# A change to a kernel

A Trainium2 kernel in raw Bass. Each change is traced through the code before it is run; then its result is given, and at the end why.

## The inputs

From the reference program:

~~~python
kernel_name = 'mk_sandwich_d2_jaxref_r8_47f64a'
~~~

The reference program's inputs, by name, type and shape:

~~~text
L0_attn_hidden_states: float32 [2, 512, 512]
L0_attn_w_qkv: float32 [512, 6144]
L0_attn_w_o: float32 [4096, 512]
L0_ffn_gate_w: float32 [1376, 512]
L0_ffn_up_w: float32 [1376, 512]
L0_ffn_down_w: float32 [512, 1376]
L0_ffn_gate_scale: float32 []
L0_ffn_up_scale: float32 []
L0_ffn_down_scale: float32 []
L1_attn_in_proj_w: float32 [18560, 512]
L1_attn_conv_w: float32 [10240, 1, 4]
L1_attn_conv_b: float32 [10240]
L1_attn_dt_bias: float32 [128]
L1_attn_D: float32 [128]
L1_attn_norm_w: float32 [8192]
L1_attn_out_proj_w: float32 [512, 8192]
L1_ffn_W: float32 [512, 512]
L1_ffn_b: float32 [512]
L1_ffn_A: float32 [64, 512]
L1_ffn_B: float32 [512, 64]
L1_ffn_gate_w: float32 [4, 512]
L1_ffn_gate_b: float32 [4]
~~~

## The kernel

This version passes the check below. Parts that the changes do not touch are left out, as marked.

~~~python
import math
from contextlib import ExitStack
import numpy as np
import concourse.bass as bass
from concourse import mybir
F32 = mybir.dt.float32
F32R = mybir.dt.float32r
BF16 = mybir.dt.bfloat16
ALU = mybir.AluOpType
ACT = mybir.ActivationFunctionType
ds = bass.ds
P = 128
BATCH, SEQ, HID = 2, 512, 512
TOK = BATCH * SEQ
TT = TOK // P
HT = HID // P
QT = SEQ // P
EPS = 1e-5
NH, NKV, HD = 32, 8, 128
GH = NH // NKV
SCALE = HD ** -0.5
INTER = 1376
FT = -(-INTER // P)
MH, MP, MN, MG, CHUNK = 128, 64, 128, 8, 128
# ... lines 25 to 43 left out
    def sem(self, name):
        self.sems.append(self.nc.alloc_semaphore(f"{self.prefix}_{name}"))
        return self.sems[-1]
# ... lines 47 to 50 left out
def mm3(pe, out, l_hi, l_lo, r_hi, r_lo, start, stop):
    pe.matmul(out, l_hi, r_hi, start=start, stop=False)
    pe.matmul(out, l_hi, r_lo, start=False, stop=False)
    return pe.matmul(out, l_lo, r_hi, start=False, stop=stop)
def f32(ap):
    return ap.bitcast(F32)
def norm_phase(nc, g, name, add=True, normalise=True, x_in=None, x_out=None):
    with ExitStack() as st:
# ... lines 59 to 80 left out
        HALF = TT // 2
        rounds = ([0] if add else []) + ([1] if normalise else [])
        with nc.Block() as block:
# ... lines 84 to 167 left out
            def _(act):
# ... lines 169 to 175 left out
                if normalise:
                    for t in range(TT + 2):
                        if t < TT:
                            if add:
                                act.wait_ge(x_done, t + 1)
                            normalised(len(rounds) - 1, 1, g.x, t, xn_done)
                        if t >= 2:
                            act.wait_ge(tr_done, t - 1)
# ... lines 184 to 195 stand in the diff
        wo_raw = [p.sb(f"wo_raw{i}", [P, HID]) for i in range(RING)]
        wo_hi = p.sb("wo_hi", [P, GH, HID], F32R)
        wo_lo = p.sb("wo_lo", [P, GH, HID], F32R)
        q_hi = p.sb("q_hi", [P, GH, SEQ], F32R)
        q_lo = p.sb("q_lo", [P, GH, SEQ], F32R)
        k_hi = p.sb("k_hi", [P, BATCH, SEQ], F32R)
        k_lo = p.sb("k_lo", [P, BATCH, SEQ], F32R)
        val = p.sb("val", [P, BATCH, QT, HD])
        dist_sb = p.sb("dist", [P, SEQ])
        coef_sb = p.sb("coef", [P, GH])
        bias = p.sb("bias", [P, GH, SEQ])
        prob = p.sb("prob", [P, QT, SEQ])
        probT = p.sb("probT", [P, 2, QT, SEQ])
        row_min = p.sb("row_min", [P, QT])
        row_sum = p.sb("row_sum", [P, QT])
        rinv = p.sb("rinv", [P, QT])
        tick = p.sb("tick", [P, 1])
        att_hi = p.sb("att_hi", [P, BATCH, GH, SEQ], F32R)
        att_lo = p.sb("att_lo", [P, BATCH, GH, SEQ], F32R)
        ps_piece = [p.ps(f"piece{i}") for i in range(2)]
# ... lines 216 to 221 stand in the diff
        coef_loaded = p.sem("coef_loaded")
        wq_hi_done = p.sem("wq_hi_done")
        wq_lo_done = p.sem("wq_lo_done")
        wo_hi_done = p.sem("wo_hi_done")
        wo_lo_done = p.sem("wo_lo_done")
# ... lines 227 to 229 left out
        piece_done = p.sem("piece_done")
        piece_hi = p.sem("piece_hi")
        piece_free = p.sem("piece_free")
# ... lines 233 to 239 left out
        pt_act = p.sem("pt_act")
        o_done = p.sem("o_done")
        o_hi = p.sem("o_hi")
        o_lo = p.sem("o_lo")
# ... lines 244 to 264 stand in the diff
        def order(last):
            return [x for at in PLACES for x in pieces(*at, last)]
        NP = len(order(False))
        NH_P = sum(x[0][0] in "qk" for x in order(False))
        def piece_index(piece, last):
            return len(FIRST) + order(last).index(piece)
        def hi_index(piece, last):
            return len(FIRST) + [x for x in order(last) if x[0][0] in "qk"].index(piece)
        def ready(piece, last):
# ... lines 274 to 279 stand in the diff
            with engine.Fori(0, NKV - 1) as j:
                body(j, False)
            body(NKV - 1, True)
        with nc.Block() as block:
            @block.sync
            def _(sp):
                sp.dma_start(dist_sb[:, :], dist).then_inc(dist_loaded, 16)
                sp.dma_start(coef_sb[:, :], coef[0]).then_inc(coef_loaded, 16)
# ... lines 288 to 294 stand in the diff
                        sp.dma_start(wo_raw[h % RING][:, :], w_o[ds(j, 1), h].rearrange("a p n -> p (a n)"))\
                          .then_inc(wo_loaded[h % RING], 16)
                    if last:
                        return
                    sp.wait_ge(bias_done, j * GH + GH)
# ... lines 300 to 313 stand in the diff
                def head_bias(h):
                    pool.tensor_tensor(bias[:, h, :], dist_sb[:, :], coef_sb[:, h:h + 1].broadcast_to([P, SEQ]),
                                       ALU.mult).then_inc(bias_done, 1)
                def split_lo(k, n):
                    pool.tensor_tensor(wq_lo[:, n, :, :], wq_raw[k % RING][:, :, :], f32(wq_hi[:, n, :, :]),
                                       ALU.subtract).then_inc(wq_lo_done, 1)
                pool.sem_inc(wo_lo_done, AHEAD)
                for k, n in enumerate(SPLIT_ORDER):
# ... lines 322 to 325 left out
                for h in range(GH):
                    head_bias(h)
                def body(j, last):
                    for h in range(GH):
                        pool.wait_ge(wo_hi_done, j * GH + h + 1)
# ... lines 331 to 334 left out
                    for slot in range(GH, SLOTS):
                        for k, n in enumerate(SPLIT_ORDER):
                            if SPLIT_SLOT[n] == slot:
                                pool.wait_ge(wq_hi_done, j * NB + NB + k + 1)
                                split_lo(k, n)
                        if slot == GH:
                            pool.wait_ge(coef_loaded, j * 16 + 32)
                        pool.wait_ge(s_free, j * NS + s_index(slot, QT - 1) + 1 + AHEAD)
                        head_bias(slot - GH)
                iterations(pool, body)
            @block.scalar
            def _(act):
                def split_hi(k, n):
                    act.activation(wq_hi[:, n, :, :], wq_raw[k % RING][:, :, :], ACT.Copy).then_inc(wq_hi_done, 1)
                def piece_to_hi(piece, bank):
                    name, b = piece
# ... lines 351 to 362 stand in the diff
                            if piece[0][0] in "qk":
                                e = piece_index(piece, last)
                                act.wait_ge(piece_done, j * NP + e + 1)
                                piece_to_hi(piece, e % 2)
                    def exp_of(i, q):
                        nk = (q + 1) * P
                        act.wait_ge(s_free, j * NS + s_index(i, q) + 1 + AHEAD)
                        act.activation(prob[:, q, 0:nk], prob[:, q, 0:nk], ACT.Exp, bias=row_min[:, q:q + 1],
                                       scale=-1.0, accum_out=row_sum[:, q:q + 1]).then_inc(e_done, 1)
                    def turn(i):
                        s = s_index(i, QT - 1)
                        act.wait_ge(t_done, j * NS + s + 1 + AHEAD)
                        act.activation(probT[:, i % 2, 0:QT, (QT - 1) * P:QT * P],
                                       ps_t[s % 2][:, :].rearrange("p (k n) -> p k n", k=QT), ACT.Copy)\
                           .then_inc(pt_act, 1)
                    def out_hi(i):
                        act.wait_ge(o_done, j * SLOTS + i + 1)
                        act.activation(att_hi[:, i // GH, i % GH, :], ps_o[:, :], ACT.Copy).then_inc(o_hi, 1)
                    for i in range(SLOTS):
# ... lines 382 to 389 left out
                        if i >= 1:
                            out_hi(i - 1)
                        if i < GH:
                            act.wait_ge(wo_loaded[i % RING], j * (16 * GH // RING) + (i // RING + 1) * 16)
# ... lines 394 to 401 stand in the diff
                    out_hi(SLOTS - 1)
                    hi_of("tail", 1)
                iterations(act, body)
            @block.vector
            def _(dve):
                def piece_lo(piece, bank):
                    name, b = piece
                    h = 0 if name == "k" else int(name[1])
                    hi, lo = (k_hi[:, b % BATCH, :], k_lo[:, b % BATCH, :]) if name == "k" else \
                             (q_hi[:, h, :], q_lo[:, h, :])
                    dve.tensor_tensor(lo, ps_piece[bank][:, :], f32(hi), ALU.subtract).then_inc(piece_free, 1)
                for sem in (s_free, ticked, pt_dve, o_lo):
# ... lines 414 to 422 stand in the diff
                            name, b = piece
                            e = piece_index(piece, last)
# ... lines 425 to 434 stand in the diff
                                dve.tensor_tensor(acc, ps_piece[e % 2][:, :], acc, ALU.add).then_inc(piece_free, 1)
                    def score_bias(i, q):
                        s = s_index(i, q)
                        nk = (q + 1) * P
                        if q == 0 and i < GH:
                            dve.wait_ge(bias_done, j * GH + i + 1)
# ... lines 441 to 444 left out
                        dve.tensor_tensor_reduce(prob[:, q, 0:nk], ps_s[s % 2][:, 0:nk],
                                                 bias[:, i % GH, SEQ - nk:SEQ], -SCALE, 3e38, ALU.add, ALU.min,
# ... lines 447 to 461 left out
                    def out_lo(i):
                        dve.wait_ge(o_hi, j * SLOTS + i + 1)
                        dve.tensor_tensor(att_lo[:, i // GH, i % GH, :], ps_o[:, :],
                                          f32(att_hi[:, i // GH, i % GH, :]), ALU.subtract).then_inc(o_lo, 1)
# ... lines 466 to 478 left out
                    for q in range(QT - 1):
                        turn(SLOTS - 1, q)
                    take("tail", 0)
                    out_lo(SLOTS - 1)
                    take("tail", 1)
                    take("tail", 2)
                iterations(dve, body)
            @block.tensor
            def _(pe):
# ... lines 488 to 508 stand in the diff
                    def run(slot, place):
                        for piece in pieces(slot, place, last):
                            name, b = piece
                            e = piece_index(piece, last)
                            pe.wait_ge(piece_free, j * NP + e - 1)
                            bank = ps_piece[e % 2]
                            if name[0] != "o":
                                if b != 1:
                                    done = split_count(block_of(name)) + (NB if b == BATCH else 0)
                                    pe.wait_ge(wq_lo_done, j * NB + done)
                                project(piece, bank)
                            else:
                                if name == "o0" and b == 0:
                                    pe.wait_ge(wo_lo_done, j * GH + GH + AHEAD)
                                rows = slice(int(name[1]) * P, (int(name[1]) + 1) * P)
                                for h in range(GH):
                                    if name == "o0":
                                        pe.wait_ge(o_lo, j * SLOTS + b * GH + h + 1 + AHEAD)
                                    mm = mm3(pe, bank[:, :], att_hi[:, b, h, rows], att_lo[:, b, h, rows],
                                             wo_hi[:, h, :], wo_lo[:, h, :], h == 0, h == GH - 1)
                                mm.then_inc(piece_done, 1)
                    def scores(i, q):
# ... lines 531 to 533 left out
                        if q == 0:
                            pe.wait_ge(piece_free, j * NP + ready((f"q{h}", b), last))
                        pe.wait_ge(s_free, j * NS + max(s - 1, 0) + AHEAD)
                        rows = slice(q * P, (q + 1) * P)
                        mm3(pe, ps_s[s % 2][:, 0:nk], q_hi[:, h, rows], q_lo[:, h, rows],
                            k_hi[:, b, 0:nk], k_lo[:, b, 0:nk], True, True).then_inc(s_done, 1)
                    def turn(i, q):
                        s = s_index(i, q)
                        pe.wait_ge(n_done, j * NS + s + 1)
                        if q >= 2:
                            pe.wait_ge(pt_dve, j * (SLOTS * (QT - 1)) + i * (QT - 1) + q - 1 + AHEAD)
                        else:
                            pe.wait_ge(pt_dve, j * (SLOTS * (QT - 1)) + i * (QT - 1) + AHEAD)
                            pe.wait_ge(pt_act, j * SLOTS + i + AHEAD)
                        for k in range(q + 1):
                            mm = pe.transpose(ps_t[s % 2][:, k * P:(k + 1) * P], prob[:, q, k * P:(k + 1) * P],
                                        g.ident[:, :])
                        mm.then_inc(t_done, 1)
# ... lines 552 to 558 stand in the diff
                        for k in range(QT):
                            mm = pe.matmul(ps_o[:, k * P:SEQ], val[:, b, k, :], probT[:, i % 2, k, k * P:SEQ],
                                           start=k == 0, stop=k == QT - 1)
                        mm.then_inc(o_done, 1)
                    for i in range(SLOTS):
# ... lines 564 to 572 left out
                    for q in range(QT):
                        turn(SLOTS - 1, q)
                    run("tail", 0)
                    weighted_sum(SLOTS - 1)
                    run("tail", 1)
                    run("tail", 2)
                iterations(pe, body)
# ... lines 580 to 589 stand in the diff
    dist = np.where(rel >= 0, np.sqrt(np.maximum(rel, 0).astype(np.float32)), np.float32(1e30)).astype(np.float32)
    base = 2.0 ** (-8.0 / NH)
    slopes = (base ** np.arange(1, NH + 1, dtype=np.float32)).astype(np.float32)
    coef = np.broadcast_to((-slopes / SCALE).reshape(NKV, 1, GH), (NKV, P, GH)).astype(np.float32).copy()
    return dist, coef
def ffn_phase(nc, g, w_gate_up, w_down, scales):
    with ExitStack() as st:
# ... lines 597 to 625 left out
        with nc.Block() as block:
# ... lines 627 to 644 left out
            def _(act):
                act.wait_ge(scales_loaded, 48)
                for n in range(2):
                    act.wait_ge(w_loaded[n], 16)
                    act.activation(w_hi[n][:, :, :], w_raw[n], ACT.Copy).then_inc(w_hi_done[n], 1)
                for sem in (silu_done,):
                    act.sem_inc(sem, AHEAD)
                with act.Fori(0, FT) as i:
# ... lines 653 to 658 left out
                    act.activation(w_hi[0][:, :, :], w_raw[0], ACT.Copy).then_inc(w_hi_done[0], 1)
# ... lines 660 to 663 left out
                    for b in range(BATCH):
                        act.wait_ge(inter_done, i * BATCH + b + 1 + AHEAD)
                        act.activation(int_hi[:, ds(i, 1), b * SEQ:(b + 1) * SEQ].rearrange("p a n -> p (a n)"),
                                       inter[b], ACT.Copy).then_inc(int_hi_done, 1)
                    act.activation(w_hi[1][:, :, :], w_raw[1], ACT.Copy).then_inc(w_hi_done[1], 1)
# ... lines 669 to 711 left out
            def _(pe):
                with pe.Fori(0, FT) as i:
                    for n in range(2):
                        pe.wait_ge(w_lo_done[n], i + 1)
                        for b in range(BATCH):
                            pe.wait_ge([silu_done, inter_done][n], i * BATCH + AHEAD)
                            cols = slice(b * SEQ, (b + 1) * SEQ)
                            for c in range(HT):
                                mm = mm3(pe, banks[n][b][:, :], w_hi[n][:, c, :], w_lo[n][:, c, :],
                                         g.xnT_hi[:, c, cols], g.xnT_lo[:, c, cols], c == 0, c == HT - 1)
                            mm.then_inc(mm_done[n], 1)
                pe.wait_ge(int_lo_done, FT * BATCH + AHEAD)
                pe.wait_ge(down_lo_done, FT + AHEAD)
                for t in range(TT):
                    rows = slice(t * P, (t + 1) * P)
                    if t >= 2:
                        pe.wait_ge(out_free, t - 1)
                    for f in range(FT):
                        mm = mm3(pe, ps_out[t % 2][:, :], int_hi[:, f, rows], int_lo[:, f, rows], down_hi[:, f, :],
                                 down_lo[:, f, :], f == 0, f == FT - 1)
                    mm.then_inc(out_done, 1)
# ... lines 733 to 740 left out
def lora_phase(nc, g, w_main, w_a_gate, w_b, bias, gate_b):
    NA = MAXR + NR
    HALF = TT // 2
    with ExitStack() as st:
# ... lines 745 to 759 left out
        ps_t = p.ps("t")
# ... lines 761 to 775 left out
        with nc.Block() as block:
# ... lines 777 to 787 left out
            def _(act):
                act.wait_ge(loaded, 80)
                act.activation(a_hi[:, :, :], a_raw[:, :, :], ACT.Copy).then_inc(a_hi_done, 1)
                for c in range(HT):
                    act.activation(w_hi[:, c, :], w_raw[:, c, :], ACT.Copy).then_inc(w_hi_done, 1)
# ... lines 793 to 799 left out
            def _(dve):
# ... lines 801 to 823 left out
                dve.tensor_tensor(score[:, :, :], score[:, :, :], wide(0, NR), ALU.subtract).then_inc(shifted, 1)
# ... lines 825 to 849 left out
            def _(pe):
                pe.wait_ge(a_lo_done, 1)
                for i in range(2):
                    for t in range(HALF):
                        rows = slice((i * HALF + t) * P, (i * HALF + t + 1) * P)
                        for c in range(HT):
                            mm = mm3(pe, ps_a[i][:, t * NA:(t + 1) * NA], g.xnT_hi[:, c, rows], g.xnT_lo[:, c, rows],
                                     a_hi[:, c, :], a_lo[:, c, :], c == 0, c == HT - 1)
                    mm.then_inc(a_done, 1)
                pe.wait_ge(w_lo_done, HT)
                def main_product(t):
                    rows = slice(t * P, (t + 1) * P)
# ... lines 862 to 888 left out
BIG = 1e30
def mamba_steps_phase(nc, g, m, c_neg_a, c_tri, c_after, c_sel_r, c_sel_l, c_mask, w_dt, dt_bias):
    with ExitStack() as st:
# ... lines 892 to 916 left out
        v_done = p.sem("v_done")
# ... lines 918 to 927 left out
        HALF = TT // 2
# ... lines 929 to 932 left out
        with nc.Block() as block:
# ... lines 934 to 950 left out
            def _(act):
                act.wait_ge(loaded, 128)
                act.activation(w_hi[:, :, :], w_raw[:, :, :], ACT.Copy).then_inc(w_hi_done, 1)
                act.wait_ge(v_done, 2)
# ... lines 955 to 965 left out
            def _(dve):
# ... lines 967 to 975 left out
                for i in range(2):
                    dve.wait_ge(dt_done, i + 1)
                    dve.tensor_tensor(v[:, i * HALF:(i + 1) * HALF, :],
                                      ps_dt[i][:, :].rearrange("p (c n) -> p c n", c=HALF),
                                      bias_sb[:, :].rearrange("p (a n) -> p a n", a=1)
                                      .broadcast_to([P, HALF, MH]), ALU.add).then_inc(v_done, 1)
# ... lines 982 to 1006 left out
            def _(pe):
                pe.wait_ge(w_lo_done, 1)
                for t in range(TT):
# ... lines 1010 to 1013 left out
                    if t % HALF == HALF - 1:
                        mm.then_inc(dt_done, 1)
                pe.wait_ge(ones_set, 1)
                pe.wait_ge(dt_a_done, 2)
                for c in range(TT):
                    mm = pe.matmul(ps_cs[c // HALF][:, (c % HALF) * CHUNK:(c % HALF + 1) * CHUNK], dt_a[:, c, :],
                                   tri[:, :], start=True, stop=True)
                    if c % HALF == HALF - 1:
                        mm.then_inc(cs_mm, 1)
# ... lines 1023 to 1030 left out
def mamba_groups_phase(nc, g, m, w_in, conv, d_skip, norm_w, w_out):
    with ExitStack() as st:
        p = Room(nc, st, "scan")
        RING, RAW = 3, 2
# ... lines 1035 to 1068 left out
        ps_t = p.ps("t")
# ... lines 1070 to 1207 left out
        with nc.Block() as block:
            @block.sync
            def _(sp):
# ... lines 1211 to 1232 left out
                def load_parameters(i):
# ... lines 1234 to 1236 left out
                    sp.dma_start(par[:, :, :, :].rearrange("p a c h -> p (a c h)"),
                                 m.par_dram[ds(i, 1)].rearrange("a p n -> p (a n)")).then_inc(par_loaded, 16)
# ... lines 1239 to 1278 left out
            def _(pool):
                def split_lo(i, w):
                    pool.wait_ge(w_hi_done, i * NIN + w + 1)
                    pool.tensor_tensor(w_lo[w % RING][:, :, :], w_raw[w % RAW][:, :, :],
                                       f32(w_hi[w % RING][:, :, :]), ALU.subtract).then_inc(w_lo_done, 1)
# ... lines 1284 to 1322 left out
            def _(act):
                def split_hi(i, w):
                    act.wait_ge(w_loaded[w % RAW], i * (16 * (NIN // RAW)) + (w // RAW + 1) * 16)
                    if w >= RING:
                        act.wait_ge(in_done, i * NIN + w - RING + 1)
                    act.activation(w_hi[w % RING][:, :, :], w_raw[w % RAW][:, :, :], ACT.Copy)\
                       .then_inc(w_hi_done, 1)
                def run(i, steps, last):
                    for step, b, n in steps:
# ... lines 1332 to 1362 left out
                        elif step == "tok":
# ... lines 1364 to 1368 left out
                            act.activation(dst, ps_t[:, :]
                                           .rearrange("p (c n) -> p c n", c=QT), ACT.Copy).then_inc(tok_done, 1)
                        elif step == "front":
                            act.wait_ge(cb_done, i * NC + cc + 1)
                            act.wait_ge(m_done, i * (NC * NQ) + cc * NQ + AHEAD)
                            act.activation(cb[:, :], ps_l[1][:, 0:CHUNK], ACT.Copy).then_inc(cb_copied, 1)
# ... lines 1375 to 1397 left out
            def _(dve):
                def run(i, steps, last):
                    own = 0
                    for step, b, n in steps:
                        cc = b * QT + n
                        if step == "wo":
                            dve.wait_ge(par_loaded, (i + 1) * (16 * NPAR))
                            dve.wait_ge(wo_hi_done, i * GT + n + 1)
                            dve.scalar_tensor_tensor(out=wo_lo[:, n, :], in0=wo_raw[n % 2][:, :],
                                                     scalar=nw_sb[:, n:n + 1], in1=f32(wo_hi[:, n, :]),
                                                     op0=ALU.mult, op1=ALU.subtract).then_inc(wo_lo_done, 1)
                        elif step == "conv":
                            at = b * NCV + n
                            bank = a_bank(n)
# ... lines 1412 to 1440 left out
                        elif step == "middle":
                            if n > 0:
                                k = b * (QT - 1) + n - 1
                                for h in range(2):
                                    bank, _, at = y_slots[cc, "off", h]
# ... lines 1446 to 1458 left out
                            for h in range(2):
                                bank, _, at = y_slots[cc, "diag", h]
# ... lines 1461 to 1469 left out
                            for h in range(2):
                                bank, _, at = y_slots[cc, "st", h]
# ... lines 1472 to 1476 left out
                                else:
                                    dve.tensor_copy(state[:, half], ps_y[bank][:, :]).then_inc(y_free, 1)
# ... lines 1479 to 1511 left out
            def _(pe):
                def run(i, steps, last):
# ... lines 1514 to 1529 left out
                    def free_y(cc, kind, h):
                        bank, before, _ = y_slots[cc, kind, h]
                        pe.wait_ge(y_free, i * NY + before + AHEAD)
                        return ps_y[bank]
                    for step, b, n in steps:
                        cc = b * QT + n
                        rows = slice(n * CHUNK, (n + 1) * CHUNK)
                        if step == "in":
                            w = b * NW + n
                            bank = free_a(b, n)
                            pe.wait_ge(w_lo_done, i * NIN + w + 1)
                            cols = slice(b % BATCH * SEQ, (b % BATCH + 1) * SEQ)
                            for c in range(HT):
                                mm = mm3(pe, bank[:, :], w_hi[w % RING][:, c, :], w_lo[w % RING][:, c, :],
                                         g.xnT_hi[:, c, cols], g.xnT_lo[:, c, cols], c == 0, c == HT - 1)
                            mm.then_inc(in_done, 1)
                        elif step == "turn_x":
                            bank = free_t("turn_x", b, n)
                            pe.wait_ge(silu_done, i * (BATCH * NCV) + b * NCV + n + 1 + AHEAD)
                            src = xs[n % 2] if n >= IX_X else b_ch
                            for c in range(QT):
                                mm = pe.transpose(bank[:, c * P:(c + 1) * P], src[:, c * P:(c + 1) * P], g.ident[:, :])
                            mm.then_inc(turn_done, 1)
# ... lines 1553 to 1560 left out
                        if step in ("front", "front_2"):
                            for q in quads(step):
                                bank = ps_l[q % 2]
# ... lines 1564 to 1573 left out
                        if step == "middle":
# ... lines 1575 to 1581 left out
                            for h in range(2):
                                bank = free_y(cc, "diag", h)
                                for k in range(GHM // 2):
# ... lines 1585 to 1587 left out
                                    mm = pe.matmul(bank[:, k * MP:(k + 1) * MP], dec[:, hh, :],
                                                   xdt[:, hh * MP:(hh + 1) * MP], start=True, stop=True)
                                mm.then_inc(ydiag_done, 1)
# ... lines 1591 to 1597 left out
                        elif step == "turn_y":
                            for h in range(2):
                                pe.wait_ge(y_free, i * NY + y_slots[cc, "diag", h][2] + 1 + AHEAD)
                                if h == 0:
                                    bank = free_t("turn_y", b, n)
                                else:
                                    pe.wait_ge(acc_done, i * NC + cc + AHEAD)
                                    bank = ps_out
                                for t in range(GT // 2):
                                    col = (h * GT // 2 + t) * P
                                    mm = pe.transpose(bank[:, t * P:(t + 1) * P], y_of(n)[:, col:col + P],
                                                      g.ident[:, :])
                                mm.then_inc(yt_done, 1)
                        elif step == "back":
# ... lines 1612 to 1615 left out
                            for t in range(GT):
                                mm = mm3(pe, ps_out[:, :], yg_hi[:, t, :], yg_lo[:, t, :], wo_hi[:, t, :],
                                         wo_lo[:, t, :], t == 0, t == GT - 1)
                            mm.then_inc(out_done, 1)
# ... lines 1620 to 1622 left out
                            for t in range(GT):
                                mm = pe.matmul(ps_l[0][:, 0:1], yg[:, t, :], ones[:, :], start=t == 0,
                                               stop=t == GT - 1)
                            mm.then_inc(ssq_done, 1)
# ... lines 1627 to 1643 left out
def mamba_layouts(in_proj_w, conv_w, conv_b, dt_bias, d_skip, norm_w, out_proj_w):
# ... lines 1645 to 1651 left out
    conv = np.concatenate([both[nx:nx + MG][:, None], both[nx + MG:][:, None], both[:nx].reshape(MG, GT, P, -1)],
                          axis=1)
# ... lines 1654 to 1660 left out
    return {
        "w_in": np.ascontiguousarray(w_in), "conv": np.ascontiguousarray(conv.transpose(0, 2, 1, 3)), "dt_bias": dt_bias,
        "d_skip": d_skip.reshape(MG, GHM), "norm_w": np.ascontiguousarray(norm_w.reshape(MG, GT, P).transpose(0, 2, 1)),
        "w_out": np.ascontiguousarray(out_proj_w.T).reshape(MG, GT, P, HID),
        "c_neg_a": np.broadcast_to(-np.arange(1, MH + 1, dtype=np.float32), (P, MH)).copy(),
        "c_tri": (row <= col).astype(np.float32), "c_after": (row > col).astype(np.float32),
        "c_sel_r": sel_r, "c_sel_l": sel_l,
        "c_mask": np.tile(np.where(row <= col, 0.0, -BIG).astype(np.float32), (1, 4)),
    }
def four_layers(nc, a, out):
    with ExitStack() as st:
        p = Room(nc, st, "all")
        class g:
            acc = p.sb("acc", [P, TT, HID])
            xnT_hi = p.sb("xnT_hi", [P, HT, TOK], F32R)
            xnT_lo = p.sb("xnT_lo", [P, HT, TOK], F32R)
            ident = p.sb("ident", [P, P])
            c_ident = a["c_ident"]
        x_dram = nc.dram_tensor("x_scratch", [TOK, HID], F32, kind="Internal").ap()
# ... lines 1680 to 1686 stand in the diff
            ffn_phase(nc, g, a["w_gate_up"], a["w_down"], [a["gate_scale"], a["up_scale"], a["down_scale"]])
            norm_phase(nc, g, "norm2", x_out=x_dram)
        mamba_phase(nc, g, **{k[2:]: v for k, v in a.items() if k.startswith("m_")})
        with ExitStack() as part:
            g.x = Room(nc, part, "last").sb("x", [P, TT, HID])
            norm_phase(nc, g, "norm3", x_in=x_dram)
            lora_phase(nc, g, a["w_main"], a["w_a_gate"], a["w_b"], a["lora_bias"], a["lora_gate_b"])
            norm_phase(nc, g, "norm4", normalise=False, x_out=out)
def kernel(**inputs):
    import concourse.bacc as bacc
# ... lines 1697 to 1703 stand in the diff
        arrays[name] = t[f"L0_ffn_{name}"].reshape(1, 1)
    scan = mamba_layouts(*(t[f"L1_attn_{name}"] for name in
                           ("in_proj_w", "conv_w", "conv_b", "dt_bias", "D", "norm_w", "out_proj_w")))
    arrays.update({f"m_{k}": v for k, v in scan.items()})
    arrays["w_main"], arrays["w_a_gate"], arrays["w_b"] = lora_layouts(
        t["L1_ffn_W"], t["L1_ffn_A"], t["L1_ffn_B"], t["L1_ffn_gate_w"])
    arrays["lora_bias"], arrays["lora_gate_b"] = t["L1_ffn_b"], t["L1_ffn_gate_b"]
    nc = bacc.Bacc("TRN2", target_bir_lowering=False, num_devices=1)
    in_map, args = {}, {}
    for name, array in arrays.items():
        array = np.ascontiguousarray(array).reshape(array.shape)
        in_map[f"in_{name}"] = array
        args[name] = nc.dram_tensor(f"in_{name}", array.shape, mybir.dt.from_np(array.dtype),
                                    kind="ExternalInput").ap()
    out = nc.dram_tensor("out", [TOK, HID], F32, kind="ExternalOutput").ap()
# ... lines 1719 to 1721 left out
~~~

## The check

Each version is built for the chip and then run in the instruction-level simulator with its race detector on. The run must end, and the outputs must be finite and agree with the reference within bounds. A version can fail by a data race, a semaphore race, a deadlock, NaN or inf, wrong values, a read of memory that it has not written, or a refusal by the build. The simulator fills memory that was never written with NaN and refuses most reads of bytes that still belong to an earlier tile. The race detector takes semaphore waits and drains, with what follows from them, as order. Queue order serves between TensorE's matmuls and transposes, except in the row-tile case below; on another engine it does not order a compute instruction's write after an earlier compute instruction's read, whatever the distance. It also counts as data races, when nothing orders them, two engines on one PSUM bank and 32-partition quadrant, reads included; two matmuls from different row tiles of one tiling mode into one bank and quadrant; and two Pool instructions in which different Q7 cores both read or both write the same 16 partitions, the cores being counted from each operand's start partition. A wait on an engine's compute instruction covers its earlier compute instructions. Most reads of SBUF or PSUM bytes last written under another tensor's name are refused, padding included.

## Change 1, to the kernel above

~~~diff
--- before.py
+++ after.py
@@ -184,12 +184,15 @@
                             act.activation(g.xnT_hi[:, :, (t - 2) * P:(t - 1) * P],
                                            tr[t % 2][:, :].rearrange("p (k n) -> p k n", k=HT), ACT.Copy)\
                                .then_inc(hi_done, 1)
-def attention_phase(nc, g, w_qkv, w_o, dist, coef):
+def attention_phase(nc, g, w_qk, w_v, w_o, dist, coef):
     with ExitStack() as st:
         p = Room(nc, st, "attn")
-        NB = GH + 2
-        KEY, VALUE = 0, 2
+        NB = GH + 1
         RING = 2
+        VB = 2
+        VW = NKV * HD // VB
+        NV = VB * TT
+        V_SLOTS = QT
         wq_raw = [p.sb(f"wq_raw{i}", [P, HT, P]) for i in range(RING)]
         wq_hi = p.sb("wq_hi", [P, NB, HT, P], F32R)
         wq_lo = p.sb("wq_lo", [P, NB, HT, P], F32R)
@@ -216,6 +219,18 @@
         ps_s = [p.ps(f"s{i}") for i in range(2)]
         ps_t = [p.ps(f"t{i}") for i in range(2)]
         ps_o = p.ps("o")
+        val_dram = nc.dram_tensor("val_scratch", [NKV, P, TT, HD], F32, kind="Internal").ap()
+        wv_raw = probT[:, :, :, :].rearrange("p a k n -> p (a k) n").rearrange("p (v c) n -> p v c n", v=VB)
+        wv_hi = att_hi[:, :, :, :].rearrange("p v c n -> p v c n")
+        wv_lo = att_lo[:, :, :, :].rearrange("p v c n -> p v c n")
+        ps_v = [ps_s[0], ps_s[1], ps_t[0], ps_t[1]]
+        wv_loaded = [p.sem(f"wv_loaded{e}") for e in range(VB * HT)]
+        wv_hi_done = p.sem("wv_hi_done")
+        wv_lo_done = p.sem("wv_lo_done")
+        v_done = p.sem("v_done")
+        v_out = p.sem("v_out")
+        v_stored = [p.sem(f"v_stored{n}") for n in range(V_SLOTS)]
+        val_loaded = [p.sem(f"val_loaded{b}") for b in range(BATCH)]
         dist_loaded = p.sem("dist_loaded")
         wq_loaded = [p.sem(f"wq_loaded{i}") for i in range(RING)]
         wo_loaded = [p.sem(f"wo_loaded{i}") for i in range(RING)]
@@ -244,21 +259,21 @@
         SLOTS = BATCH * GH
         NS = SLOTS * QT
         def block_of(name):
-            return {"k": KEY, "v": VALUE, "q0": 1, "q1": 3, "q2": 4, "q3": 5}[name]
+            return {"k": 0, "q0": 1, "q1": 2, "q2": 3, "q3": 4}[name]
         PLACES = {
-            (0, 0): [("q1", 0)], (0, 1): [("v", 0)],
+            (0, 1): [("q1", 0)],
             (1, 1): [("q2", 0)],
             (2, 1): [("q3", 0)],
             (3, 0): [("k", 1)], (3, 1): [("q0", 1)],
-            (4, 0): [("q1", 1)], (4, 1): [("v", 1)],
-            (5, 0): [("q2", 1)], (5, 1): [("o0", 0), ("o1", 0)],
-            (6, 0): [("q3", 1)], (6, 1): [("o2", 0)],
-            (7, 1): [("o3", 0)],
+            (4, 1): [("q1", 1)],
+            (5, 0): [("q2", 1)], (5, 1): [("o0", 0)],
+            (6, 0): [("q3", 1)], (6, 1): [("o1", 0)],
+            (7, 0): [("o2", 0)], (7, 1): [("o3", 0)],
             ("tail", 0): [("k", BATCH)], ("tail", 1): [("q0", BATCH)],
             ("tail", 2): [(f"o{q}", 1) for q in range(QT)],
         }
         FIRST = [("k", 0), ("q0", 0)]
-        SPLIT_SLOT = [4, 5, 6, 5, 6, 7]
+        SPLIT_SLOT = [4, 5, 5, 6, 7]
         SPLIT_ORDER = sorted(range(NB), key=lambda n: (SPLIT_SLOT[n], n))
         def pieces(slot, place, last):
             return [x for x in PLACES.get((slot, place), []) if not (last and x[1] == BATCH)]
@@ -274,6 +289,8 @@
             return FIRST.index(piece) + 1 if piece in FIRST else piece_index(piece, last) + 1
         def split_count(n):
             return SPLIT_ORDER.index(n) + 1
+        def wq_loads(k):
+            return k // RING + 1, len(range(k % RING, NB, RING))
         def s_index(i, q):
             return i * QT + q
         def iterations(engine, body):
@@ -288,7 +305,24 @@
                 for k, n in enumerate(SPLIT_ORDER):
                     if k >= RING:
                         sp.wait_ge(wq_lo_done, k - RING + 1)
-                    sp.dma_start(wq_raw[k % RING][:, :, :], w_qkv[0, n]).then_inc(wq_loaded[k % RING], 16)
+                    sp.dma_start(wq_raw[k % RING][:, :, :], w_qk[0, n]).then_inc(wq_loaded[k % RING], 16)
+                    if k == RING - 1:
+                        for v in range(VB):
+                            for c in range(HT):
+                                sp.dma_start(wv_raw[:, v, c, :], w_v[v, :, c, :]).then_inc(wv_loaded[v * HT + c], 16)
+                for e in range(NV):
+                    v, t = e // TT, e % TT
+                    sp.wait_ge(v_out, e + 1)
+                    sp.dma_start(val_dram[v * NKV // VB:(v + 1) * NKV // VB, :, t, :].rearrange("k p d -> p k d"),
+                                 prob[:, e % V_SLOTS, :].rearrange("p (k d) -> p k d", d=HD)).then_inc(v_stored[e % V_SLOTS], 16)
+                for n in range(V_SLOTS):
+                    sp.wait_ge(v_stored[n], 16 * NV // V_SLOTS)
+                for b in range(BATCH):
+                    sp.dma_start(val[:, b, :, :], val_dram[0, :, b * QT:(b + 1) * QT, :]).then_inc(val_loaded[b], 16)
+                def load_val(j, b):
+                    sp.wait_ge(o_done, j * SLOTS + (b + 1) * GH)
+                    sp.dma_start(val[:, b, :, :], val_dram[ds(j + 1, 1), :, b * QT:(b + 1) * QT, :]
+                                 .rearrange("a p q d -> p (a q) d")).then_inc(val_loaded[b], 16)
                 def body(j, last):
                     for h in range(GH):
                         sp.wait_ge(wo_lo_done, j * GH + max(h - RING + 1, 0) + AHEAD)
@@ -300,14 +334,19 @@
                     sp.dma_start(coef_sb[:, :], coef[ds(j + 1, 1)].rearrange("a p n -> p (a n)"))\
                       .then_inc(coef_loaded, 16)
                     for k, n in enumerate(SPLIT_ORDER):
-                        sp.wait_ge(wq_lo_done, j * NB + NB + k - RING + 1)
+                        sp.wait_ge(wq_lo_done, j * NB + NB + max(k - RING + 1, 0))
                         sp.dma_start(wq_raw[k % RING][:, :, :],
-                                     w_qkv[ds(j + 1, 1), n].rearrange("a p k n -> p (a k) n"))\
+                                     w_qk[ds(j + 1, 1), n].rearrange("a p k n -> p (a k) n"))\
                           .then_inc(wq_loaded[k % RING], 16)
+                        if k == RING - 1:
+                            load_val(j, 0)
+                    load_val(j, 1)
                 iterations(sp, body)
                 for n in range(RING):
                     sp.wait_ge(wo_loaded[n], 16 * NKV * GH // RING)
-                    sp.wait_ge(wq_loaded[n], 16 * NKV * NB // RING)
+                    sp.wait_ge(wq_loaded[n], 16 * NKV * wq_loads(n)[1])
+                for b in range(BATCH):
+                    sp.wait_ge(val_loaded[b], 16 * NKV)
                 sp.wait_ge(coef_loaded, 16 * NKV)
             @block.gpsimd
             def _(pool):
@@ -351,12 +390,17 @@
                     dst = k_hi[:, b % BATCH, :] if name == "k" else q_hi[:, int(name[1]), :]
                     act.activation(dst, ps_piece[bank][:, :], ACT.Copy).then_inc(piece_hi, 1)
                 for k, n in enumerate(SPLIT_ORDER):
-                    act.wait_ge(wq_loaded[k % RING], (k // RING + 1) * 16)
+                    act.wait_ge(wq_loaded[k % RING], wq_loads(k)[0] * 16)
                     split_hi(k, n)
+                    if k == RING - 1:
+                        for e in range(VB * HT):
+                            v, c = e // HT, e % HT
+                            act.wait_ge(wv_loaded[e], 16)
+                            act.activation(wv_hi[:, v, c, :], wv_raw[:, v, c, :], ACT.Copy).then_inc(wv_hi_done, 1)
+                            if e < len(FIRST):
+                                act.wait_ge(piece_done, e + 1)
+                                piece_to_hi(FIRST[e], e % 2)
                 act.sem_inc(pt_act, AHEAD)
-                for e, piece in enumerate(FIRST):
-                    act.wait_ge(piece_done, e + 1)
-                    piece_to_hi(piece, e % 2)
                 def body(j, last):
                     def hi_of(slot, place):
                         for piece in pieces(slot, place, last):
@@ -394,8 +438,8 @@
                             act.activation(wo_hi[:, i, :], wo_raw[i % RING][:, :], ACT.Copy).then_inc(wo_hi_done, 1)
                         for k, n in enumerate(SPLIT_ORDER):
                             if SPLIT_SLOT[n] == i and not last:
-                                act.wait_ge(wq_loaded[k % RING],
-                                             j * (16 * NB // RING) + ((NB + k) // RING + 1) * 16)
+                                first, per = wq_loads(k)
+                                act.wait_ge(wq_loaded[k % RING], j * (16 * per) + (per + first) * 16)
                                 split_hi(k, n)
                     turn(SLOTS - 1)
                     hi_of("tail", 0)
@@ -414,9 +458,21 @@
                     dve.sem_inc(sem, AHEAD)
                 dve.memset(g.acc[:, :, :], 0.0).then_inc(acc_clear, 1)
                 dve.wait_ge(acc_clear, 1)
-                for e, piece in enumerate(FIRST):
-                    dve.wait_ge(piece_hi, e + 1)
-                    piece_lo(piece, e % 2)
+                for e in range(VB * HT):
+                    v, c = e // HT, e % HT
+                    dve.wait_ge(wv_hi_done, e + 1)
+                    dve.tensor_tensor(wv_lo[:, v, c, :], wv_raw[:, v, c, :], f32(wv_hi[:, v, c, :]), ALU.subtract)\
+                       .then_inc(wv_lo_done, 1)
+                    if e < len(FIRST):
+                        dve.wait_ge(piece_hi, e + 1)
+                        piece_lo(FIRST[e], e % 2)
+                for e in range(NV):
+                    dve.wait_ge(v_done, e + 1)
+                    if e >= V_SLOTS:
+                        dve.wait_ge(v_stored[e % V_SLOTS], 16 * (e // V_SLOTS))
+                    dve.tensor_copy(prob[:, e % V_SLOTS, :], ps_v[e % len(ps_v)][:, :]).then_inc(v_out, 1)
+                for n in range(V_SLOTS):
+                    dve.wait_ge(v_stored[n], 16 * NV // V_SLOTS)
                 def body(j, last):
                     def take(slot, place):
                         for piece in pieces(slot, place, last):
@@ -425,10 +481,6 @@
                             if name[0] in "qk":
                                 dve.wait_ge(piece_hi, j * NH_P + hi_index(piece, last) + 1)
                                 piece_lo(piece, e % 2)
-                            elif name == "v":
-                                dve.wait_ge(piece_done, j * NP + e + 1)
-                                dve.tensor_copy(val[:, b, :, :], ps_piece[e % 2][:, :]
-                                                .rearrange("p (k n) -> p k n", k=QT)).then_inc(piece_free, 1)
                             else:
                                 dve.wait_ge(piece_done, j * NP + e + 1)
                                 acc = g.acc[:, b * QT + int(name[1]), :]
@@ -488,21 +540,26 @@
                 def project(piece, bank):
                     name, b = piece
                     n, b = block_of(name), b % BATCH
-                    if name == "v":
-                        for q in range(QT):
-                            rows = slice((b * QT + q) * P, (b * QT + q + 1) * P)
-                            for c in range(HT):
-                                mm = mm3(pe, bank[:, q * P:(q + 1) * P], g.xnT_hi[:, c, rows], g.xnT_lo[:, c, rows],
-                                         wq_hi[:, n, c, :], wq_lo[:, n, c, :], c == 0, c == HT - 1)
-                    else:
-                        cols = slice(b * SEQ, (b + 1) * SEQ)
-                        for c in range(HT):
-                            mm = mm3(pe, bank[:, :], wq_hi[:, n, c, :], wq_lo[:, n, c, :], g.xnT_hi[:, c, cols],
-                                     g.xnT_lo[:, c, cols], c == 0, c == HT - 1)
+                    cols = slice(b * SEQ, (b + 1) * SEQ)
+                    for c in range(HT):
+                        mm = mm3(pe, bank[:, :], wq_hi[:, n, c, :], wq_lo[:, n, c, :], g.xnT_hi[:, c, cols],
+                                 g.xnT_lo[:, c, cols], c == 0, c == HT - 1)
                     mm.then_inc(piece_done, 1)
                 for e, piece in enumerate(FIRST):
                     pe.wait_ge(wq_lo_done, split_count(block_of(piece[0])))
                     project(piece, ps_piece[e % 2])
+                for e in range(NV):
+                    v, t = e // TT, e % TT
+                    bank, rows = ps_v[e % len(ps_v)], slice(t * P, (t + 1) * P)
+                    if e >= len(ps_v):
+                        pe.wait_ge(v_out, e - len(ps_v) + 1)
+                    for c in range(HT):
+                        if t == 0:
+                            pe.wait_ge(wv_lo_done, v * HT + c + 1)
+                        mm = mm3(pe, bank[:, :], g.xnT_hi[:, c, rows], g.xnT_lo[:, c, rows], wv_hi[:, v, c, :],
+                                 wv_lo[:, v, c, :], c == 0, c == HT - 1)
+                    mm.then_inc(v_done, 1)
+                pe.wait_ge(v_out, NV)
                 for sem in (t_done,):
                     pe.sem_inc(sem, AHEAD)
                 def body(j, last):
@@ -552,7 +609,7 @@
                     def weighted_sum(i):
                         b = i // GH
                         if i % GH == 0:
-                            pe.wait_ge(piece_free, j * NP + ready(("v", b), last))
+                            pe.wait_ge(val_loaded[b], j * 16 + 16)
                         pe.wait_ge(pt_dve, j * (SLOTS * (QT - 1)) + (i + 1) * (QT - 1) + AHEAD)
                         pe.wait_ge(pt_act, j * SLOTS + i + 1 + AHEAD)
                         pe.wait_ge(o_lo, j * SLOTS + i + AHEAD)
@@ -580,10 +637,11 @@
 def attention_layouts(w_qkv, w_o):
     q = w_qkv[:, :NH * HD].reshape(HT, P, NKV, GH, HD)
     k = w_qkv[:, NH * HD:NH * HD + NKV * HD].reshape(HT, P, NKV, 1, HD)
-    v = w_qkv[:, NH * HD + NKV * HD:].reshape(HT, P, NKV, 1, HD)
-    qkv = np.concatenate([k, q[:, :, :, 0:1], v, q[:, :, :, 1:]], axis=3)
+    v = w_qkv[:, NH * HD + NKV * HD:].reshape(HT, P, 2, NKV * HD // 2)
+    qk = np.concatenate([k, q], axis=3)
     wo = np.ascontiguousarray(w_o.reshape(NKV, GH, HD, HID).transpose(0, 2, 1, 3))
-    return np.ascontiguousarray(qkv.transpose(2, 3, 1, 0, 4)), np.ascontiguousarray(wo.transpose(0, 2, 1, 3))
+    return (np.ascontiguousarray(qk.transpose(2, 3, 1, 0, 4)), np.ascontiguousarray(v.transpose(2, 1, 0, 3)),
+            np.ascontiguousarray(wo.transpose(0, 2, 1, 3)))
 def attention_constants():
     row, col = np.arange(P)[:, None], np.arange(SEQ)[None, :]
     rel = (SEQ - P) + row - col
@@ -1680,7 +1738,7 @@
         with ExitStack() as part:
             g.x = Room(nc, part, "first").sb("x", [P, TT, HID])
             norm_phase(nc, g, "norm0", add=False, x_in=a["x"])
-        attention_phase(nc, g, a["w_qkv"], a["w_o"], a["c_dist"], a["c_coef"])
+        attention_phase(nc, g, a["w_qk"], a["w_v"], a["w_o"], a["c_dist"], a["c_coef"])
         with ExitStack() as part:
             g.x = Room(nc, part, "middle").sb("x", [P, TT, HID])
             norm_phase(nc, g, "norm1", x_in=a["x"])
@@ -1697,7 +1755,7 @@
     from concourse.bass_utils import run_bass_kernel_spmd
     t = {k: np.asarray(v) for k, v in inputs.items()}
     arrays = {"x": t["L0_attn_hidden_states"].reshape(TOK, HID), "c_ident": np.eye(P, dtype=np.float32)}
-    arrays["w_qkv"], arrays["w_o"] = attention_layouts(t["L0_attn_w_qkv"], t["L0_attn_w_o"])
+    arrays["w_qk"], arrays["w_v"], arrays["w_o"] = attention_layouts(t["L0_attn_w_qkv"], t["L0_attn_w_o"])
     arrays["c_dist"], arrays["c_coef"] = attention_constants()
     arrays["w_gate_up"], arrays["w_down"] = ffn_layouts(t["L0_ffn_gate_w"], t["L0_ffn_up_w"], t["L0_ffn_down_w"])
     for name in ("gate_scale", "up_scale", "down_scale"):
~~~

### Trace

1. Hunks in diff order.
 - Constants: `NB` 6→5, `VB=2`, `VW=512`, `NV=16`, `V_SLOTS=4`.
 - `val_dram` [8,128,8,128]; `wv_raw` is a view of `probT`, `wv_hi`/`wv_lo` are views of `att_hi`/`att_lo`, and `ps_v` is the four banks of `ps_s` and `ps_t`. There are 18 new semaphores.
 - `block_of`, `PLACES` and `SPLIT_SLOT` are renumbered; `wq_loads` is new.
 - SP: loads of `w_v`, stores of `prob` to DRAM, loads of `val`, new `wq_raw` waits.
 - ACT: `wv_hi` splits interleaved with the FIRST pieces, new `wq_loaded` thresholds.
 - DVE: `wv_lo`, copies from `ps_v` to `prob`; the "v" branch is removed.
 - PE: 16 value products; `weighted_sum` waits `val_loaded`.
 - Layouts and call sites.

2. Piece counts. `PLACES` gives q1,q2,q3 (0); k1; q0,q1,q2 (1); o0; q3; o1; o2; o3; then k2, q0(2), and four o pieces. `NP` = 12+6 = 18, and `NH_P` = 8+2 = 10. Is bank `e % 2` still consistent across iterations? 18 is even, indices run 2..19, and the next iteration starts at 20, so yes. In the last iteration the tail o pieces take 14..17, with the same parity. PE waits `j * NP + e - 1`, which is the release of piece e-2. Closed.

3. Does every piece exist before its user? q1(0) moves to (0,1), as q2(0) sits at (1,1) for slot 2, so the same place serves slot 1. q1(1) at (4,1) serves slot 5. o0 at (5,1) keeps its `o_lo` wait, and o1..o3 follow it on PE. (7,0) is a newly used place; the slot loops are left out, but `hi_of`, `take` and `run` are generic in place and every slot 0..7 is looped.

4. Weight overwrite by the next head. The last old-weight reads are k1 (3,0), q0 (3,1), q1 (4,1), q2 (5,0), q3 (6,0); splits come at slots 4,5,5,6,7. ACT has waited `piece_done` for each in `hi_of` at an earlier slot. Pool's lo write waits `wq_hi_done`, so it follows transitively. The old "v" at (4,1) with split slot 5 was the same distance. Closed.

5. `wq_raw` ring with odd `NB`. Ring 0 carries k=0,2,4 (per 3) and ring 1 carries k=1,3 (per 2). Next-head load k=0 waits `wq_lo_done` ≥ 5j+5, so the old k=4 is consumed; k=1 waits the same; k=2 waits 5j+6, after new k=0. ACT thresholds at j=0: k=0 waits (3+1)*16=64, k=1 waits (2+1)*16=48, k=4 waits 96. At j=6, k=4 waits 6*48+96=384, equal to the final `16*8*3`. Ring 1 ends at 256. Exact. No second DMA on a semaphore is issued before the earlier one was waited on and consumed.

6. Startup deadlock? SP issues wq 0 and 1, then eight `w_v` loads with no wait, then k=2 waiting `wq_lo_done` ≥ 1. ACT does hi 0 and 1, then `wv_hi` e=0, then waits `piece_done` 1. PE's k piece needs `wq_lo_done` 1, the q0 piece needs 2; both hi halves are already issued before the wv loop, and Pool follows. DVE needs `wv_hi_done` 1, incremented before ACT waits for the piece. PE e=0..3 need only lo 1..4, and e=4 waits `v_out` 1; DVE reaches its copies after all eight lo steps, none of which depends on PE's value loop. ACT then needs wq k=2, whose SP wait is already met. SP reaches the stores after k=4, which needs `wq_lo_done` 3. No cycle. Lines 322-325 of Pool are left out; the printed `split_lo` follows `SPLIT_ORDER`.

7. Steady-state deadlock through `load_val(j, 0)`, sitting between k=1 and k=2? It waits `o_done` ≥ 8j+4, from `weighted_sum(3)`. ACT needs k=2 only at slot 5; k=0 and k=1 are already loaded. `weighted_sum(3)` needs ACT's turn(3) and out_hi(2), not slot 5 splits, going by the tail pattern where turn(SLOTS-1) follows the loop. Afterwards k=2 needs new lo 0 (Pool slot 4), k=3 needs lo 1, k=4 needs lo 2, both Pool slot 5, before ACT slots 6 and 7. `load_val(j, 1)` waits 8j+8, from the tail, and SP issues all five loads of the next head before it. No cycle.

8. Staging in `prob`. DVE copy e≥4 waits `v_stored[e % 4]` ≥ 16*(e//4): e=4 →16, e=12 →48. SP stores e after `v_out` e+1. Each slot has four stores, final value 64, and `16 * NV // V_SLOTS` = 64. DVE waits all four before the body's `tensor_tensor_reduce` rewrites `prob`, so the DMA reads are ordered. One store per semaphore is in flight.

9. PSUM. `ps_v[e % 4]` is rewritten by PE after `v_out` e-3: e=4 waits 1, e=15 waits 12. Before `scores`, `pe.wait_ge(v_out, NV)` covers all DVE reads. In each bank c=0..3 accumulates as one group, start at c==0. DVE copies PSUM to SBUF, and DMA touches SBUF and DRAM only, which the Trainium skill's PSUM page requires.

10. Borrowed SBUF. `probT` [2,4,512] becomes [2,4,512], each `w_v[v, :, c, :]` being [128,512] on its own semaphore. ACT reads after `wv_loaded`; DVE's subtract waits `wv_hi_done`, and ACT's wait thereby covers its DMA read. Later DVE writes of `probT`: could they race DVE's own read, since queue order does not serve? PE's products wait `wv_lo_done` 8 and DVE waits `v_done` 16, so that order exists. ACT's turn writes `probT` after `t_done`, behind PE. `att_hi` is overwritten by `out_hi(0)` after `o_done`, hence after all PE and DVE reads of `wv_hi`; `att_lo` after `o_hi`. The views retain their tensor's name. F32R operands are written as F32R by ACT and DVE.

11. DRAM round trip. Values: `v` layout [HT,P,2,512]→[2,P,HT,512]; product rows are the tokens of tile t, columns four heads. Store goes to heads 4v..4v+3, shape [128,4,128] on both sides. All 8 heads × 8 tiles are written before loading, by the four `v_stored` waits on SP, which satisfies the skill's DMA rule to wait for the full completion count. Load `[a p q d -> p (a q) d]` with a=1 gives [128,4,128], as `val[:, b]` is; the same merge form serves `w_qk`.

12. `val` reuse. PE waits `val_loaded[b]` ≥ 16j+16; the reload waits `o_done` 8j+4 or 8j+8, so all four weighted sums of that batch are done. Final 16*8=128 matches 1+7 loads.

13. Removed "v" block: its wait on `piece_free` at `weighted_sum` is replaced by `val_loaded`, and no other wait names "v". `qk` as [NKV,5,P,HT,HD] is indexed `w_qk[0, n]` → [P,HT,HD]; k=0 and q=1..4 agree with `block_of`. SBUF shrinks, since `wq_hi` and `wq_lo` lose one block each.

14. Weighing. No printed line leaves an unordered access, a missing increment or a wrong index. The riskiest access is the reload of `val` and the reuse of `prob`/`probT`; `sp.wait_ge(o_done, j * SLOTS + (b + 1) * GH)` and DVE's `v_done`/`v_stored` waits close them. The remaining risk lies in the left-out slot loops. The forecast is a pass.

Verdict before the run: it passes the check (chance of passing: 88 in 100).

### Result

The version passed the check. It also gave the right result on a Trainium2 chip.

## Why change 1 passed

A near version failed with a semaphore race:

~~~text
SemaphoreRace: Activation (I-530) waits for semaphore $100 attn_wv_loaded >= 16, which can be met by SP (I-255) (incremented it to 16) and also by SP (I-262) (incremented it to 128): on hardware the wait may pass after either.
~~~

From that version to this one:

~~~diff
--- before.py
+++ after.py
@@ -225,10 +225,10 @@
         wv_lo = att_lo[:, :, :, :].rearrange("p v c n -> p v c n")
         ps_v = [ps_s[0], ps_s[1], ps_t[0], ps_t[1]]
-        wv_loaded = p.sem("wv_loaded")
+        wv_loaded = [p.sem(f"wv_loaded{e}") for e in range(VB * HT)]
         wv_hi_done = p.sem("wv_hi_done")
         wv_lo_done = p.sem("wv_lo_done")
         v_done = p.sem("v_done")
         v_out = p.sem("v_out")
-        v_stored = p.sem("v_stored")
+        v_stored = [p.sem(f"v_stored{n}") for n in range(V_SLOTS)]
         val_loaded = [p.sem(f"val_loaded{b}") for b in range(BATCH)]
         dist_loaded = p.sem("dist_loaded")
@@ -310,11 +310,12 @@
                         for v in range(VB):
                             for c in range(HT):
-                                sp.dma_start(wv_raw[:, v, c, :], w_v[v, :, c, :]).then_inc(wv_loaded, 16)
+                                sp.dma_start(wv_raw[:, v, c, :], w_v[v, :, c, :]).then_inc(wv_loaded[v * HT + c], 16)
                 for e in range(NV):
                     v, t = e // TT, e % TT
                     sp.wait_ge(v_out, e + 1)
                     sp.dma_start(val_dram[v * NKV // VB:(v + 1) * NKV // VB, :, t, :].rearrange("k p d -> p k d"),
-                                 prob[:, e % V_SLOTS, :].rearrange("p (k d) -> p k d", d=HD)).then_inc(v_stored, 16)
-                sp.wait_ge(v_stored, 16 * NV)
+                                 prob[:, e % V_SLOTS, :].rearrange("p (k d) -> p k d", d=HD)).then_inc(v_stored[e % V_SLOTS], 16)
+                for n in range(V_SLOTS):
+                    sp.wait_ge(v_stored[n], 16 * NV // V_SLOTS)
                 for b in range(BATCH):
                     sp.dma_start(val[:, b, :, :], val_dram[0, :, b * QT:(b + 1) * QT, :]).then_inc(val_loaded[b], 16)
@@ -395,5 +396,5 @@
                         for e in range(VB * HT):
                             v, c = e // HT, e % HT
-                            act.wait_ge(wv_loaded, 16 * (e + 1))
+                            act.wait_ge(wv_loaded[e], 16)
                             act.activation(wv_hi[:, v, c, :], wv_raw[:, v, c, :], ACT.Copy).then_inc(wv_hi_done, 1)
                             if e < len(FIRST):
@@ -469,7 +470,8 @@
                     dve.wait_ge(v_done, e + 1)
                     if e >= V_SLOTS:
-                        dve.wait_ge(v_stored, 16 * (e - V_SLOTS + 1))
+                        dve.wait_ge(v_stored[e % V_SLOTS], 16 * (e // V_SLOTS))
                     dve.tensor_copy(prob[:, e % V_SLOTS, :], ps_v[e % len(ps_v)][:, :]).then_inc(v_out, 1)
-                dve.wait_ge(v_stored, 16 * NV)
+                for n in range(V_SLOTS):
+                    dve.wait_ge(v_stored[n], 16 * NV // V_SLOTS)
                 def body(j, last):
                     def take(slot, place):
~~~

The place most easily broken is the counting of DMA completions that are in flight together. SP issues eight `w_v` loads with no wait between them, and up to four stores of `prob` can be in flight.

In the near version all eight loads raised one `wv_loaded`, and ACT waited `16 * (e + 1)`. The message names the first such wait: `attn_wv_loaded >= 16` can be met by I-255 and also by I-262, which took the count to 128. The Trainium skill's DMA page gives the rule: a DMA's 16 increments come from engines that finish independently, so two DMAs in flight on one semaphore can fill each other's count. It asks for one semaphore per in-flight slot.

The passing code has `.then_inc(wv_loaded[v * HT + c], 16)` and `act.wait_ge(wv_loaded[e], 16)`: one load, one semaphore.

The stores follow the same rule with `v_stored[e % V_SLOTS]`. A slot's next store needs `sp.wait_ge(v_out, e + 1)`, and DVE raises that only after `dve.wait_ge(v_stored[e % V_SLOTS], 16 * (e // V_SLOTS))`, so each slot has one store in flight. The near version's shared `v_stored` had the same pattern; the message shown names only `attn_wv_loaded`, so a failure there is likely but not run.

The trace in hindsight. Steps 8 and 10 decided it: "one store per semaphore is in flight" and each `w_v` load "being [128,512] on its own semaphore". Step 14 ranked the reuse of `val`, `prob` and `probT` as riskiest, while the near version failed on the load count that step 10 passed over in half a sentence.

Step 1's "There are 18 new semaphores." holds: the lists give 8 `wv_loaded`, 4 single ones, 4 `v_stored` and 2 `val_loaded`, which is 18. The last comparison in step 4 is false: the old `VALUE` was block 2, and the old `SPLIT_SLOT = [4, 5, 6, 5, 6, 7]` gives that block slot 6, not 5, so the old "v" at (4, 1) stood two slots before its split, where q1 at (4, 1) now stands one. The rest of step 4 does not rest on that comparison, since ACT's wait on `piece_done` still comes in an earlier slot than each split.

Steps 3 and 7 leaned on left-out slot loops, and step 6 on left-out Pool lines; the pass settles those doubts for the simulator, and the chip run gave the right result.

To carry over. When a change issues several DMAs without waits between them, check that each one in flight has its own semaphore or that every wait on a shared one counts all of them, and that a slot's next DMA is issued only after a wait on the previous one's full count.
